# A change to a kernel

A Trainium2 kernel in raw Bass. Each change is traced through the code before it is run; then its result is given, and at the end why.

## The inputs

From the reference program:

~~~python
kernel_name = 'mk_gnn_resnorm_d1_gnn_r8_36cd62'
_drawn_inputs = setup_inputs
def setup_inputs(seed: int=0):
    np.random.seed(seed)
    _w = jnp.asarray
    def _rec_inputs():
        import jax
        import jax.numpy as jnp
        _gk = jax.random.key(seed)
        x = -0.000202 + 1 * jax.random.normal(jax.random.fold_in(_gk, 1), (12500, 128), jnp.float32)
        _s = jax.random.randint(jax.random.fold_in(_gk, 2), (100000,), 0, 12500, jnp.int32)
        _d = jax.random.randint(jax.random.fold_in(_gk, 3), (100000,), 0, 12500, jnp.int32)
        _loop = jnp.arange(12500, dtype=jnp.int32)
        src = jnp.concatenate([_s, _d, _loop])
        dst = jnp.concatenate([_d, _s, _loop])
        _o = jnp.argsort(dst, stable=True)
        src = src[_o]
        dst = dst[_o]
        edge_attr_128 = -4.21973e-05 + 0.999841 * jax.random.normal(jax.random.fold_in(_gk, 11), (212500, 128), jnp.float32)
        return (x, src, dst, edge_attr_128)
    x, src, dst, edge_attr_128 = _rec_inputs()
    def _L0_gnn_setup():
        import jax, jax.numpy as jnp
        import numpy as np
        NUM_HEADS = 8
        BN_EPS = 1e-05
        ATTN_EPS = 1e-06
        key = jax.random.key(seed)
        N, E, D = (6250, 75000, 128)
        ks = jax.random.split(key, 7)
        s = 1.0 / np.sqrt(D).astype(np.float32)
        return {'x': jax.random.normal(ks[0], (N, D), jnp.float32), 'edge_attr': jax.random.normal(ks[1], (E, D), jnp.float32), 'WQ': jax.random.normal(ks[2], (D, D), jnp.float32) * s, 'WK': jax.random.normal(ks[3], (D, D), jnp.float32) * s, 'WV': jax.random.normal(ks[4], (D, D), jnp.float32) * s, 'WE': jax.random.normal(ks[5], (D, D), jnp.float32) * s, 'bn_gamma': jnp.ones((D,), jnp.float32), 'bn_beta': jnp.zeros((D,), jnp.float32), 'edge_index': jax.random.randint(ks[6], (2, E), 0, N, dtype=jnp.int32)}
    _L0_gnn_all = _L0_gnn_setup()
    _L0_gnn_in = {k: v for k, v in _L0_gnn_all.items() if k in ('WQ', 'WK', 'WV', 'WE', 'bn_gamma', 'bn_beta')}
    del _L0_gnn_all
    return {'x': x, 'src': src, 'dst': dst, 'edge_attr_128': edge_attr_128, 'L0_gnn_WQ': _L0_gnn_in['WQ'], 'L0_gnn_WK': _L0_gnn_in['WK'], 'L0_gnn_WV': _L0_gnn_in['WV'], 'L0_gnn_WE': _L0_gnn_in['WE'], 'L0_gnn_bn_gamma': _L0_gnn_in['bn_gamma'], 'L0_gnn_bn_beta': _L0_gnn_in['bn_beta']}
def setup_inputs(seed=0):
    import zlib
    import numpy as np
    out = dict(_drawn_inputs(seed))
    spreads = {'L0_gnn_bn_gamma': (1.0, 0.2), 'L0_gnn_bn_beta': (0.0, 0.1)}
    factors = {}
    for name, (base, spread) in spreads.items():
        noise = np.random.default_rng([zlib.crc32(name.encode()), seed]).standard_normal(out[name].shape)
        drawn = base * np.exp(spread * noise) if base else spread * noise
        out[name] = jnp.asarray(drawn.astype(out[name].dtype))
    for name, factor in factors.items():
        out[name] = (out[name] * factor).astype(out[name].dtype)
    return out
~~~

## The kernel

This version passes the check below. Parts that the changes do not touch are left out, as marked.

~~~python
P = 128
HEADS = 8
TILES = 4
EG = P * TILES
WIN = 42
PARTS = 3
ROWS = WIN * PARTS
# ... lines 8 to 22 stand in the diff
SHIFT = 8
REACH = 640
HALF = 128
FAR = -(1 << 20)
E_REAL = 212500
# ... lines 28 to 30 left out
def build(nc, x, xT, src, dst, dst_rows, first, first_tiles, edgeT, wq, wk, wv, we, gamma, beta, out):
# ... lines 32 to 39 left out
    N, D = out.shape
    NX = xT.shape[1]
    NG = edgeT.shape[0] * QUAD
    NT = NG * TILES
    E = E_REAL
    DH = D // HEADS
    KV = 2 * D
    TURNS = NG // SLOTS
    LAST_TILES = -(-(E - (NG - 1) * EG) // P)
    CHUNKS = -(-N // NB)
    SWEEP = -(-N // (2 * HALF))
    NPAD = SWEEP * 2 * HALF
    LASTB = N - (TURNS - 1) * BLK
    MOST = LASTB // TILES
    ZW = BLK + REACH + WIN
    PIECE = TILES * KV
    ROOM0 = SLOTS - LIFT
# ... lines 57 to 63 stand in the diff
        def bank(name):
            return ctx.enter_context(nc.psum_tensor(name, [P, 512], F32))
        def sem(name):
            return ctx.enter_context(nc.semaphore(name))
        kv_rows = nc.dram_tensor("kv_rows", (N, KV), F32).ap()
        q_rows = nc.dram_tensor("q_rows", (NX, PARTS * D), BF16).ap()
        q_parts = q_rows.rearrange("n (k d) -> (n k) d", k=PARTS)
        rel_rows = nc.dram_tensor("rel_rows", (NG, EG), BF16).ap()
        z_far = nc.dram_tensor("z_far", (HEADS, N), F32).ap()
# ... lines 73 to 75 left out
        agg_ps = [bank(f"agg_ps{b}") for b in range(2)]
        aux_ps = bank("aux_ps")
        msg_ps = [agg_ps[b][:, 0:WIN] for b in range(2)]
        z_ps = [agg_ps[b][0:HEADS, 64:64 + WIN] for b in range(2)]
# ... lines 80 to 86 stand in the diff
        q_ps = [aux_ps, spare_ps]
        yT_ps = [spare_ps] + qe_ps + eh_ps + agg_ps + [aux_ps]
        acc = sb("acc", [P, NPAD])
        ring = sb("ring", [P, SLOTS * PIECE])
        kv = ring[:, :].rearrange("p (s j d) -> p s j d", s=SLOTS, j=TILES)
        ea = sb("ea", [P, EARS, EG])
        src_t = sb("src_t", [P, NT], I32)
        rel_t = sb("rel_t", [P, NT])
        dst_t = rel_t[:, :].bitcast(I32)
        first_t = sb("first_t", [P, NG], I32)
        ident = sb("ident", [P, P])
        centre = sb("centre", [P, P])
        ones = sb("ones", [P, 1])
        iota = sb("iota", [P, HALF])
        iota_i = sb("iota_i", [P, HALF], I32)
        minus_w = sb("minus_w", [P, 1])
        sel0 = sb("sel0", [2 * HEADS, HEADS])
        w_kv = sb("w_kv", [P, KV])
        w_q = sb("w_q", [P, D])
        we_sb = sb("we_sb", [P, D])
        gam = sb("gam", [P, 1])
# ... lines 108 to 111 left out
        inside = sb("inside", [P, 1])
        stray_i = sb("stray_i", [1, 1], I32)
# ... lines 114 to 116 left out
        onehot = sb("onehot", [P, 8, TILES, WIN])
# ... lines 118 to 124 left out
        z_live = sb("z_live", [P, ZW])
# ... lines 126 to 136 left out
        ZP = 80
        zeros = ea[0:ZP, 0:3, :].rearrange("p s e -> p (s e)")[:, 0:HEADS * N // ZP]
# ... lines 139 to 141 left out
        KVB = 8
        TP = NT // P
        dst_r = sb("dst_r", [P, NT], I32)[:, :]
        rel_r = rel_wide[:, :, :].rearrange("p s e -> p (s e)")[:, 0:NT]
        first_r, low_r, high_r, mid_r = (sb(f"{k}_r", [P, TP], I32) for k in ("first", "low", "high", "mid"))
        turn_r, lag_r, end_r = (sb(f"{k}_r", [P, TP]) for k in ("turn", "lag", "end"))
        steps_i = xq[:, BLK - WIN:BLK].bitcast(I32)
        steps = xq[:, BLK - 2 * WIN:BLK - WIN]
        tile_i = xq[:, 0:TP * TURNS].bitcast(I32)
        raw = sb("raw", [P, RAWS, EG])
        MORE = KVB - ROOM0 - RAWS
        more_raw = onehot[:, :, :, :].rearrange("p s j w -> p (s j w)")[:, 0:MORE * EG].rearrange("p (s e) -> p s e", e=EG)
        assert MORE <= AHEAD
        lift_x = [xs[:, :], z_wide[:, :, :].rearrange("p q d -> p (q d)")]
        lift_t = [spare_ps, aux_ps]
# ... lines 157 to 163 stand in the diff
        BANKS = len(yT_ps)
        PAIRS = TURNS // 2
        o_rows = ring[:, (ROOM0 - 2) * PIECE:ROOM0 * PIECE].rearrange("p (s j d) -> p s j d", s=4, j=TILES)
# ... lines 167 to 171 left out
        idx_landed = [sem(f"idx_landed{k}") for k in range(3)]
# ... lines 173 to 176 left out
        proj_low = sem("proj_low")
        proj_high = sem("proj_high")
        kv_stored = [sem(f"kv_stored{s}") for s in range(KVB)]
        setup_step = sem("setup_step")
        inside_done = sem("inside_done")
        inside_sum = sem("inside_sum")
        stray_known = sem("stray_known")
        acc_clear = sem("acc_clear")
        zeros_made = sem("zeros_made")
        z_zeroed = sem("z_zeroed")
        zps_clear = sem("zps_clear")
# ... lines 188 to 191 left out
        q_rem = sem("q_rem")
# ... lines 193 to 203 left out
        rel_made = sem("rel_made")
# ... lines 205 to 219 left out
        fin_x = sem("fin_x")
        fin_z = sem("fin_z")
        z_turned = sem("z_turned")
        z_shifted = sem("z_shifted")
        z_moved = sem("z_moved")
        zr_done = sem("zr_done")
        zw_done = sem("zw_done")
        rT_turned = sem("rT_turned")
        att_done = sem("att_done")
        h_done = sem("h_done")
# ... lines 230 to 247 left out
        st_src, st_dst, st_safe = (sb(f"st_{k}", [P, TILES], I32) for k in ("src", "dst", "safe"))
# ... lines 249 to 256 left out
        late_landed = [sem(f"late_landed{k}") for k in range(PIECES)]
# ... lines 258 to 269 left out
        def strays(eng, before, group_body, after, count_of=NG):
            eng.wait_ge(stray_known, 1)
            count = eng.value_load(stray_i[0:1, 0:1], min_val=0, max_val=E)
            with eng.If(count > 0):
                before()
                with eng.Fori(0, count_of) as g:
                    group_body(g)
                after()
        def group(t, u, k=0):
            return t + (u + k) // SLOTS, (u + k) % SLOTS, t * SLOTS + u + k
        def room_of(s):
            return (s + ROOM0) % SLOTS
# ... lines 282 to 289 left out
        def early(n, count):
            return isinstance(n, int) and n < count
# ... lines 292 to 300 left out
        def stores_into(s):
            return 16 * sum(len(pieces_of(nodes_of(c))) for c in range(s, CHUNKS, KVB))
# ... lines 303 to 314 left out
        def _(sp):
            sp.dma_start(src_t[:, 0:LIFT * TILES], src[:, 0:LIFT * TILES]).then_inc(idx_landed[0], 16)
            for k, w in enumerate((wk, wv)):
                sp.dma_start(w_kv[:, k * D:(k + 1) * D], w).then_inc(w_landed, 16)
            for k, (lo, hi) in enumerate(LOADS):
                sp.dma_start(xT_early[:, lo:hi], xT[:, lo:hi]).then_inc(x_landed[k], 16)
                if k == 1:
                    sp.wait_ge(zeros_made, 1)
                    sp.dma_start(z_far.rearrange("h n -> (h n)").rearrange("(p c) -> p c", p=ZP), zeros).then_inc(z_zeroed, 16)
# ... lines 324 to 330 left out
                if k == 2:
                    sp.dma_start(dst_t, dst).then_inc(ends_landed, 16)
                    sp.dma_start(first_t[:, :], first.rearrange("(a g) -> a g", a=1).to_broadcast([P, NG])).then_inc(ends_landed, 16)
            soon = (LIFT + SOON) * TILES
            sp.dma_start(src_t[:, LIFT * TILES:soon], src[:, LIFT * TILES:soon]).then_inc(idx_landed[1], 16)
# ... lines 336 to 339 left out
            for c in range(CHUNKS):
                s, parts = c % KVB, nodes_of(c)
                sp.wait_ge(proj_low, c + 1)
                sp.wait_ge(proj_high, c + 1)
                for lo, hi in pieces_of(parts):
                    sp.dma_start(rows_of(kv_rows, c)[lo:hi], kv[lo:hi, s, :, :]).then_inc(kv_stored[s], 16)
                if c in Q_STORES:
                    k = Q_STORES[c]
                    sp.wait_ge(q_lo, k + 1)
                    sp.dma_start(q_block(k * BLK), q_st[0:BLK // TILES, k % 2].rearrange("p j k d -> p j (k d)")).then_inc(q_stored, 16)
# ... lines 350 to 356 stand in the diff
                    sp.wait_ge(st_begun, g + 1)
                    sp.dma_start(st_ea, edgeT[ds(quad, 1), :, k * EG:(k + 1) * EG].rearrange("a d e -> (a d) e")).then_inc(st_loaded, 16)
                    for to, ends in ((st_src, src), (st_dst, dst)):
                        sp.dma_start(to[:, :], ends[:, ds(g * TILES, TILES)]).then_inc(st_loaded, 16)
            def store_far():
                sp.wait_ge(st_begun, NG + 1)
# ... lines 363 to 365 left out
            strays(sp, lambda: None, stray_loads, store_far, NG // QUAD)
            sp.wait_ge(inside_done, 1)
# ... lines 368 to 387 left out
            def load_finished_z(t, n0, size):
                sp.wait_ge(z_turned, t)
                sp.dma_start(z_live[HEADS:2 * HEADS, 0:size], z_far[:, ds(n0, size)]).then_inc(fin_z, 16)
# ... lines 391 to 393 left out
            def edge_turn(t):
                turn = t if isinstance(t, int) else None
                for u in range(SLOTS):
                    if u == 0:
                        sp.wait_ge(q_stored, 16 * (t + 2) if turn != TURNS - 1 else 16 * (TURNS + 1))
                        if turn not in (0, TURNS - 1):
                            sp.wait_ge(q_ready, t + 2)
                            sp.dma_start(xq[:, :], xT[:, ds(t * BLK + 2 * BLK, BLK)]).then_inc(xq_landed, 16)
                    if u == 8 and turn != 0:
# ... lines 403 to 408 left out
                    if u == 15 and turn not in (0, TURNS - 1):
                        sp.wait_ge(q_lo, t + 3)
# ... lines 411 to 416 stand in the diff
            edge_turn(TURNS - 1)
            for u in range(PIECES):
                if u == 0:
                    load_finished_z(TURNS, (TURNS - 1) * BLK, LASTB)
                if u == PIECES - 1:
                    load_finished_x(TURNS, (TURNS - 1) * BLK, LASTB)
                sp.wait_ge(agg_ready, NG - SLOTS + u + 1)
                lo, hi = u * PIECE, min(N, (u + 1) * PIECE)
# ... lines 425 to 432 left out
                sp.wait_ge(out_stored[s], 16 * sum(len(out_pieces(k)) for k in range(s, TURNS, 4)))
# ... lines 434 to 440 stand in the diff
            nc.gpsimd.iota(iota_i[:, :], pattern=[[1, HALF]], base=0, channel_multiplier=0).then_inc(consts_made, 1)
            nc.gpsimd.iota(steps_i, pattern=[[-PARTS, WIN]], base=-PARTS, channel_multiplier=1).then_inc(consts_made, 1)
            nc.gpsimd.iota(tile_i.rearrange("p (i w) -> p i w", w=TURNS), pattern=[[1, TP], [-SLOTS * TILES, TURNS]], base=-SLOTS * TILES, channel_multiplier=TP).then_inc(consts_made, 1)
            nc.gpsimd.iota(base_i, pattern=[[BLK, TURNS + 1], [0, SLOTS]], base=-BLK, channel_multiplier=0).then_inc(consts_made, 1)
            def stray_gathers(g):
# ... lines 446 to 454 left out
            def lift(g, landed):
                for j in range(TILES):
                    pool.indirect_dma_start(
                        out=raw_of(g, j), out_offset=None, in_=x,
                        in_offset=bass.IndirectOffsetOnAxis(ap=src_t[:, g * TILES + j:g * TILES + j + 1], axis=0),
                    ).then_inc(landed, 16)
            def strays_over():
                pool.wait_ge(st_begun, NG + 1)
                pool.wait_ge(st_stored, 16)
                for g in range(LIFT):
                    lift(g, st_gathered)
            pool.wait_ge(idx_landed[0], 16)
            for g in range(LIFT):
                if g >= 2:
                    pool.wait_ge(proj_high, PACE[g - 2])
# ... lines 470 to 479 stand in the diff
                    pool.wait_ge(idx_landed[1], 16)
                if n == LIFT + SOON:
                    pool.wait_ge(idx_landed[2], 16)
                if n >= SLOTS:
                    pool.wait_ge(agg_ready, n - SLOTS + 1)
                for j in range(tiles_of(n)):
                    pool.indirect_dma_start(
# ... lines 487 to 496 stand in the diff
                for u in range(k * BLK // PIECE, (k * BLK + size - 1) // PIECE + 1):
# ... lines 498 to 502 left out
                cut = min(max(LIFT * PIECE - k * BLK, 0), size)
                for lo, hi in ((0, cut), (cut, size)):
                    if lo < hi:
                        y_in, x_in = (a.rearrange("d (p j) -> d p j", j=TILES) for a in (y_one[:, k % 4, lo:hi], late(k * BLK + lo, k * BLK + hi)))
                        op = nc.gpsimd.tensor_tensor(by_tile[:, lo // TILES:hi // TILES, :], y_in, x_in, ALU.add)
                op.then_inc(y_done, 1)
        @block.scalar
        def _(act):
# ... lines 511 to 514 left out
            def middle(k, b, rest, parts):
                act.wait_ge(q_rem, k + 1)
                nc.scalar.copy(q_st[0:parts, b, :, 1, :], rest[0:parts]).then_inc(q_mid, 1)
            QP = BLK // TILES
            for c in range(CHUNKS):
                parts = nodes_of(c)
                act.wait_ge(proj_ready, 2 * c + 1)
                if c >= KVB:
                    act.wait_ge(kv_stored[c % KVB], 16 * (c // KVB))
                rows = kv[0:parts, c % KVB, 0:2, :].rearrange("p j d -> p (j d)")
                nc.scalar.copy(rows, proj_ps[c % 3][0][0:parts, :]).then_inc(proj_low, 1)
                if c == 1:
                    for k in range(2):
                        highest(k, k, q_ps[k], QP)
# ... lines 529 to 538 stand in the diff
                nc.scalar.copy(st_xT, aux_ps[:, :]).then_inc(st_copied, 1)
                act.wait_ge(st_clip, g + 1)
                nc.scalar.activation(score[:, 0, :], sclip[:, 1, :], ACT.Exp).then_inc(st_exp, 1)
                act.wait_ge(st_added, (g + 1) * SWEEP)
            strays(act, lambda: None, stray_activations, lambda: act.wait_ge(st_stored, 16))
            act.wait_ge(st_begun, 1)
            def place(t, u, k):
                turn, s, n = group(t, u, k)
                half = s // QUAD % (EARS // QUAD)
                if s % QUAD == 0:
                    act.wait_ge(rel_landed[half], 16 * twice(turn, s))
                if not early(n, 4):
# ... lines 551 to 553 left out
                nc.scalar.activation(ohT[:, s % 4, :], ohT[:, s % 4, :], ACT.Relu, scale=-1.0, bias=ones[0:ROWS, :]).then_inc(ohT_made, 1)
# ... lines 555 to 569 left out
            def lift_copy(g):
                act.wait_ge(lift_turned, g + 1)
                if g >= 2:
                    act.wait_ge(proj_ready, 2 * (CHUNKS + g - 1))
                nc.scalar.copy(lift_x[g % 2], lift_t[g % 2][:, :]).then_inc(lift_copied, 1)
            def lift_keep(g):
                act.wait_ge(proj_ready, 2 * (CHUNKS + g) + 1)
                if room_of(g) < KVB:
                    act.wait_ge(kv_stored[room_of(g)], stores_into(room_of(g)))
                rows = kv[:, room_of(g), 0:2, :].rearrange("p j d -> p (j d)")
                nc.scalar.copy(rows, lift_ps[g % 2][0][:, :]).then_inc(proj_low, 1)
            def late_copy(g):
                act.wait_ge(lift_turned, g + 1)
                act.wait_ge(proj_ready, 2 * (CHUNKS + g - 1))
# ... lines 584 to 589 stand in the diff
                turn = t if isinstance(t, int) else None
                left = SLOTS if turn == TURNS - 1 else 2 * SLOTS
                for u in range(SLOTS):
                    exponent(t, u)
                    if turn == 0 and u + AHEAD < LIFT:
                        late_keep(u + AHEAD)
                    if turn not in (0, TURNS - 1):
                        if u == 3:
                            highest(t + 2, 0, aux_ps, QP)
                        if u == 5:
                            middle(t + 2, 0, rest_ps, QP)
                    if turn != 0:
# ... lines 602 to 656 left out
        def _(pe):
# ... lines 658 to 663 left out
            for c in range(CHUNKS):
                parts = nodes_of(c)
                pe.wait_ge(x_landed[load_of(c)], 16)
                for half in range(2):
                    if c >= 3:
                        pe.wait_ge((proj_low, proj_high)[half], c - 2)
# ... lines 670 to 675 left out
                    for k in range(2):
                        project_q(q_ps[k], xT_early[:, k * BLK:(k + 1) * BLK], BLK)
# ... lines 678 to 688 stand in the diff
                for j in range(TILES):
                    op = pe.transpose(aux_ps[:, j * P:(j + 1) * P], st_x[:, j, :], ident[:, :])
# ... lines 691 to 706 left out
            strays(pe, lambda: None, stray_products, lambda: pe.wait_ge(st_gathered, 16 * TILES * (2 * NG + LIFT)))
# ... lines 708 to 712 left out
            def lift_turn(g):
                pe.wait_ge(kv_landed[room_of(g)], 16 * TILES)
# ... lines 715 to 719 left out
            def lift_project(g):
                pe.wait_ge(lift_copied, g + 1)
                for half in range(2):
                    if g >= 2:
                        pe.wait_ge((proj_low, proj_high)[half], CHUNKS + g - 1)
# ... lines 725 to 732 left out
            pe.wait_ge(proj_low, CHUNKS + AHEAD)
            pe.wait_ge(proj_high, CHUNKS + AHEAD)
            def late_turn(g):
                pe.wait_ge(kv_landed[room_of(g)], 16 * TILES)
                pe.wait_ge(proj_high, CHUNKS + g)
# ... lines 738 to 740 left out
            def late_project(g):
                pe.wait_ge(lift_copied, g + 1)
                for half in range(2):
                    if half == 0:
                        pe.wait_ge(proj_low, CHUNKS + g)
# ... lines 746 to 749 left out
            def spread_q(t, u, k):
                turn, s, n = group(t, u, k)
                pe.wait_ge(win_landed[s % EARS], 16 * twice(turn, s))
# ... lines 753 to 756 left out
            def edge_product(t, u, k):
                turn, s, n = group(t, u, k)
                if s % QUAD == 0:
                    pe.wait_ge(ea_landed[s // QUAD % (EARS // QUAD)], 16 * twice(turn, s))
# ... lines 761 to 787 left out
            def edge_turn(t):
                turn = t if isinstance(t, int) else None
# ... lines 790 to 834 left out
                    last = pe.matmul(yT_ps[k % BANKS][0:size // TILES, j * P:(j + 1) * P], y_sum[:, s, j * (size // TILES):(j + 1) * (size // TILES)], centre[:, :], start=True, stop=True)
                last.then_inc(yT_ready, 1)
# ... lines 837 to 842 stand in the diff
            nc.vector.memset(eps_ln[:, :], LN_EPS)
            dve.wait_ge(consts_made, 5)
            nc.vector.tensor_scalar(centre[:, :], ident[:, :], -1.0 / D, None, ALU.add)
            nc.vector.tensor_tensor(sel0[:, :], ident[0:2 * HEADS, 0:HEADS], ident[0:2 * HEADS, HEADS:2 * HEADS], ALU.add)
            nc.vector.tensor_scalar(steps, steps_i, 0.0, None, ALU.is_ge).then_inc(setup_step, 1)
            dve.wait_ge(setup_step, 1)
            nc.vector.tensor_reduce(minus_w[:, :], steps, AX.X, ALU.add).then_inc(setup_step, 1)
            dve.wait_ge(setup_step, 2)
            nc.vector.tensor_scalar(minus_w[:, :], minus_w[:, :], -1.0, None, ALU.mult)
            nc.vector.tensor_copy(iota[:, :], iota_i[:, :]).then_inc(consts_cast, 1)
            tiles = tile_i.rearrange("p (i w) -> p i w", w=TURNS)
            for k, (reached, count, lag) in enumerate(((kq, turn_r, 0), (q_rest, lag_r, (SLOTS - LAG) * TILES))):
                flags = reached[:, :, :].rearrange("p j d -> p (j d)")[:, 0:TP * TURNS].rearrange("p (i w) -> p i w", w=TURNS)
                nc.vector.tensor_scalar(flags, tiles, float(-lag), None, ALU.is_ge).then_inc(tile_step, 1)
                dve.wait_ge(tile_step, 2 * k + 1)
                nc.vector.tensor_reduce(count[:, :], flags, AX.X, ALU.add).then_inc(tile_step, 1)
            dve.wait_ge(tile_step, 4)
            nc.vector.tensor_scalar(low_r[:, :], lag_r[:, :], float(BLK), float(-BLK), ALU.mult, ALU.add).then_inc(tile_step, 1)
            nc.vector.tensor_scalar(end_r[:, :], turn_r[:, :], float(BLK), float(REACH), ALU.mult, ALU.add).then_inc(tile_step, 1)
            dve.wait_ge(tile_step, 6)
            nc.vector.tensor_scalar(high_r[:, :], end_r[:, :], float(N - WIN), None, ALU.min).then_inc(tile_step, 1)
            dve.wait_ge(wqe_landed, 32)
            nc.vector.tensor_scalar(w_q[:, :], w_q[:, :], DH ** -0.5, None, ALU.mult).then_inc(wq_scaled, 1)
            def remainder(k, b, q, rest, parts):
                dve.wait_ge(q_hi, k + 1)
                whole = q[0:parts, :].rearrange("p (j d) -> p j d", j=TILES)
                nc.vector.tensor_tensor(rest[0:parts], whole, q_st[0:parts, b, :, 0, :], ALU.subtract).then_inc(q_rem, 1)
# ... lines 870 to 872 left out
            def clear(c):
                hi = c * NB + nodes_of(c) * TILES if c < CHUNKS - 1 else NPAD
                nc.vector.memset(acc[:, c * NB:hi], 0.0).then_inc(acc_clear, 1)
            for c in range(CHUNKS):
                parts = nodes_of(c)
                dve.wait_ge(proj_ready, 2 * c + 2)
                if c >= KVB:
                    dve.wait_ge(kv_stored[c % KVB], 16 * (c // KVB))
                rows = kv[0:parts, c % KVB, 2:4, :].rearrange("p j d -> p (j d)")
                nc.vector.tensor_copy(rows, proj_ps[c % 3][1][0:parts, :]).then_inc(proj_high, 1)
                if c == 2:
                    remainder(0, 0, q_ps[0], q_rest, QP)
                    remainder(1, 1, q_ps[1], kq, QP)
# ... lines 886 to 894 stand in the diff
                if c == 6:
                    dve.wait_ge(q_ready, 3)
# ... lines 897 to 900 left out
                if c == 7:
                    dve.wait_ge(ends_landed, 32)
                    nc.vector.tensor_scalar(hi_i, base_i[:, SLOTS:SLOTS + NG], float(REACH), float(N - WIN), ALU.add, ALU.min).then_inc(setup_step, 1)
                    nc.vector.tensor_tensor(mid_i, first_t[:, :], base_i[:, SLOTS - LAG:SLOTS - LAG + NG], ALU.max).then_inc(setup_step, 1)
# ... lines 905 to 915 left out
                if c == 12:
# ... lines 917 to 919 left out
                    wide = first_r[:, :].unsqueeze(2).to_broadcast([P, TP, P])
                    nc.vector.tensor_tensor(rel_r.rearrange("p (i e) -> p i e", e=P), dst_r.rearrange("p (i e) -> p i e", e=P), wide, ALU.subtract).then_inc(rel_made, 1)
# ... lines 922 to 925 left out
                if c == 16:
# ... lines 927 to 936 stand in the diff
            dve.wait_ge(zps_clear, 4)
            dve.wait_ge(acc_clear, CHUNKS)
            def weigh(v_room, room, done):
                v = v_room.rearrange("p j (h d) -> p j h d", d=DH)
                tiles = v_room.shape[1]
                wide = room.rearrange("p (j h) -> p j h", j=tiles).unsqueeze(3).to_broadcast([P, tiles, HEADS, DH])
                nc.vector.tensor_tensor(v, v, wide, ALU.mult).then_inc(done, 1)
            def stray_clear():
                for s in range(KVB):
                    dve.wait_ge(kv_stored[s], stores_into(s))
                for g in range(LIFT):
                    dve.wait_ge(kv_landed[room_of(g)], 16 * TILES)
                nc.vector.memset(st_z, 0.0).then_inc(st_cleared, 1)
                dve.wait_ge(st_cleared, 1)
            def stray_sums(g):
# ... lines 952 to 957 left out
                nc.vector.tensor_tensor(kq[:, :, :], st_kv[:, :, 0:D], eh_ps[1][:, :].rearrange("p (j d) -> p j d", j=TILES), ALU.mult).then_inc(st_step, 1)
                dve.wait_ge(st_step, done + 1)
                nc.vector.tensor_tensor(kq[:, :, :], kq[:, :, :], eh_ps[0][:, :].rearrange("p (j d) -> p j d", j=TILES), ALU.mult).then_inc(st_step, 1)
                dve.wait_ge(st_step, done + 2)
                nc.vector.tensor_reduce(ssum[:, :], kq[:, :, :].rearrange("p j (h d) -> p (j h) d", d=DH), AX.X, ALU.add).then_inc(st_step, 1)
# ... lines 963 to 967 left out
                nc.vector.scalar_tensor_tensor(out=st_in[:, :], in0=rel, scalar=float(WIN), in1=st_low[:, :], op0=ALU.is_lt, op1=ALU.mult).then_inc(st_step, 1)
                nc.vector.tensor_scalar(st_key_hi[:, :], st_dst[:, :], 1.0, None, ALU.add).then_inc(st_step, 1)
                dve.wait_ge(st_step, done + 6)
                nc.vector.tensor_scalar(st_low[:, :], st_in[:, :], -1.0, 1.0, ALU.mult, ALU.add).then_inc(st_step, 1)
                dve.wait_ge(st_step, done + 7)
                nc.vector.tensor_tensor(st_in[:, :], st_key_hi[:, :], st_low[:, :], ALU.mult).then_inc(st_step, 1)
                dve.wait_ge(st_step, done + 8)
                KEYS = 2 * (SWEEP + 1)
                nc.vector.tensor_scalar(st_key[:, :], st_in[:, :], -1.0, None, ALU.add).then_inc(st_keyed, 1)
                nc.vector.tensor_scalar(st_key_hi[:, :], st_in[:, :], -1.0 - HALF, None, ALU.add).then_inc(st_keyed, 1)
                dve.wait_ge(st_exp, g + 1)
                weigh(st_kv[:, :, D:KV], score[:, 0, :], st_keyed)
                def sweep(v):
# ... lines 981 to 993 left out
                    for key in (st_key, st_key_hi):
                        nc.vector.tensor_scalar(key[:, :], key[:, :], -2.0 * HALF, None, ALU.add).then_inc(st_keyed, 1)
# ... lines 996 to 1000 left out
            strays(dve, stray_clear, stray_sums, lambda: dve.wait_ge(st_stored, 16))
# ... lines 1002 to 1009 left out
            def range_of(t, u, k):
                _, _, n = group(t, u, k)
                return dve.value_load(first_t[0:1, ds(n, 1)], min_val=0, max_val=N - WIN)
            def add_range(t, u, k, node):
                turn, s, n = group(t, u, k)
                dve.wait_ge(agg_ready, n + 1)
                if not early(n, 1):
                    dve.wait_ge(agg_added, n)
                place = nc.s_assert_within(node - turn * BLK + (BLK if s < SHIFT else 0), 0, ZW - WIN,
                                           skip_runtime_bounds_check_because="first was bounded on the chip to the blocks of its turn")
                nodes, heads = acc[:, ds(node, WIN)], z_live[0:HEADS, ds(place, WIN)]
                nc.vector.tensor_tensor(nodes, nodes, msg_ps[s % 2], ALU.add)
                nc.vector.tensor_tensor(heads, heads, z_ps[s % 2], ALU.add).then_inc(agg_added, 1)
            def none(width):
                return zero_ps.to_broadcast([HEADS, width])
            def move_z(t):
                dve.wait_ge(agg_added, t * SLOTS + SHIFT)
                dve.wait_ge(z_turned, t + 1)
                dve.wait_ge(z_moved, 3 * t + 2)
                nc.vector.tensor_tensor(z_live[0:HEADS, 0:BLK], z_live[0:HEADS, BLK:2 * BLK], none(BLK), ALU.add).then_inc(z_moved, 1)
                dve.wait_ge(z_moved, 3 * t + 3)
                nc.vector.tensor_tensor(z_live[0:HEADS, BLK:ZW - BLK], z_live[0:HEADS, 2 * BLK:ZW], none(ZW - 2 * BLK), ALU.add).then_inc(z_moved, 1)
                dve.wait_ge(z_moved, 3 * t + 4)
                nc.vector.memset(z_live[0:HEADS, ZW - BLK:ZW], 0.0).then_inc(z_moved, 1)
                dve.wait_ge(z_moved, 3 * t + 5)
            def z_reciprocal(t, parts):
                dve.wait_ge(z_shifted, t)
                nc.vector.reciprocal(z_rec[0:parts, :], z_eps[0:parts, :]).then_inc(zr_done, 1)
            def attend(t, n0, size):
                dve.wait_ge(rT_turned, t)
                m = acc[:, ds(n0, size)]
                nc.vector.tensor_tensor(aux_ps[:, 0:size], m, aux_ps[:, 0:size], ALU.mult).then_inc(att_done, 1)
            def add_x(t, n0, size):
                dve.wait_ge(fin_x, 16 * t)
                dve.wait_ge(att_done, t)
                nc.vector.tensor_tensor(acc[:, ds(n0, size)], aux_ps[:, 0:size], xs[:, 0:size], ALU.add).then_inc(h_done, 1)
            def measure(t, n0, size):
                dve.wait_ge(h_done, t + 1)
# ... lines 1048 to 1053 stand in the diff
                turn = t if isinstance(t, int) else None
                left = SLOTS if turn == TURNS - 1 else 2 * SLOTS
                for u in range(SLOTS):
                    go, s, n = group(t, u)
                    b = s % 2
                    room = room_of(s)
                    if early(n, LIFT):
                        dve.wait_ge(proj_low, CHUNKS + n + 1)
                        dve.wait_ge(proj_high, CHUNKS + n + 1)
# ... lines 1063 to 1068 left out
                    nc.vector.tensor_tensor(rows, kv[:, room, 0:tiles, 0:D], qe, ALU.mult).then_inc(kq_done, 1)
# ... lines 1070 to 1074 left out
                    nc.vector.tensor_tensor(rows, rows, eh, ALU.mult).then_inc(prod_done, 1)
                    dve.wait_ge(prod_done, n + 1)
                    sums = tiles * HEADS
                    nc.vector.tensor_reduce(ssum[:, 0:sums], rows.rearrange("p j (h d) -> p (j h) d", d=DH), AX.X, ALU.add).then_inc(ssum_done, 1)
                    dve.wait_ge(ssum_done, n + 1)
                    nc.vector.tensor_scalar(sclip[:, b, 0:sums], ssum[:, 0:sums], -5.0, 5.0, ALU.max, ALU.min).then_inc(clip_done, 1)
                    if not early(n, 2):
                        add_range(t, u, -2, node)
                    if u + 3 < left:
                        one_hot(t, u, 3, b)
                    dve.wait_ge(exp_done, n + 1)
                    weigh(kv[:, room, 0:tiles, D:KV], score_ps[b][:, 0:sums], msg_done)
                    if turn == 0 and u + AHEAD < LIFT:
                        late_keep(u + AHEAD)
                    if turn == 0 and u == SHIFT + 1:
                        dve.wait_ge(proj_high, CHUNKS + LIFT)
                        nc.vector.memset(zero_ps, 0.0).then_inc(z_moved, 1)
                    if turn not in (0, TURNS - 1):
                        if u == 4:
                            remainder(t + 2, 0, aux_ps, rest_ps, QP)
                        if u == 6:
                            lowest(t + 2, 0, rest_ps, QP)
                    if u == SHIFT + 1:
                        move_z(t)
                    if turn != 0:
# ... lines 1100 to 1106 left out
            for g in range(AHEAD):
                dve.wait_ge(proj_ready, 2 * (CHUNKS + g) + 2)
                if room_of(g) < KVB:
                    dve.wait_ge(kv_stored[room_of(g)], stores_into(room_of(g)))
                rows = kv[:, room_of(g), 2:4, :].rearrange("p j d -> p (j d)")
                nc.vector.tensor_copy(rows, lift_ps[g % 2][1][:, :]).then_inc(proj_high, 1)
            dve.wait_ge(lift_copied, AHEAD)
            dve.wait_ge(z_moved, 1)
            for u in range(3):
                one_hot(0, u, 0, 0)
            edge_turn(0)
            with dve.Fori(1, TURNS - 1) as t:
                edge_turn(t)
# ... lines 1120 to 1123 left out
            dve.wait_ge(agg_added, NG)
            z_reciprocal(TURNS, LASTB // TILES)
            attend(TURNS, (TURNS - 1) * BLK, LASTB)
            add_x(TURNS, (TURNS - 1) * BLK, LASTB)
            measure(TURNS, (TURNS - 1) * BLK, LASTB)
# ... lines 1129 to 1131 left out
            nc.vector.tensor_scalar(bn[:, 5:6], bn[:, 0:1], -1.0, None, ALU.mult).then_inc(bn_step, 1)
# ... lines 1133 to 1136 left out
            nc.vector.tensor_tensor(bn[:, 4:5], bn[:, 3:4], gam[:, :], ALU.mult).then_inc(bn_step, 1)
            dve.wait_ge(bn_step, 4)
            nc.vector.tensor_scalar(bn[:, 6:7], bn[:, 4:5], bn[:, 5:6], bet[:, :], ALU.mult, ALU.add).then_inc(bn_step, 1)
            def y_variance(k):
                i, half, parts = k // 2, k % 2 * TILES, size_of(k) // TILES
                dve.wait_ge(ysq_done, k + 1)
                nc.vector.tensor_reduce(ysq[0:parts, i % 2, half:half + TILES], y_sq[k % 2][0:parts, :].rearrange("p (j d) -> p j d", j=TILES), AX.X, ALU.add).then_inc(yvar_done, 1)
# ... lines 1144 to 1146 left out
            def normalise(k):
# ... lines 1148 to 1152 left out
                nc.vector.tensor_tensor(o_rows[0:parts, s], yT_ps[k % BANKS][0:parts, :].rearrange("p (j d) -> p j d", j=TILES), wide, ALU.mult).then_inc(o_done, 1)
            def add_first(k):
# ... lines 1155 to 1158 left out
                nc.vector.tensor_tensor(y_sum[:, k, 0:BLK].rearrange("d (j p) -> d p j", j=TILES), y_in, x_in, ALU.add).then_inc(y_first, 1)
# ... lines 1160 to 1174 left out
def kernel(**inputs):
# ... lines 1176 to 1179 left out
    x, src, dst, edge = (np.asarray(inputs[k]) for k in ("x", "src", "dst", "edge_attr_128"))
# ... lines 1181 to 1209 left out
~~~

## The check

Each version is built for the chip and then run in the instruction-level simulator with its race detector on. The run must end, and the outputs must be finite and agree with the reference within bounds. A version can fail by a data race, a semaphore race, a deadlock, NaN or inf, wrong values, a read of memory that it has not written, or a refusal by the build. The simulator fills memory that was never written with NaN and refuses most reads of bytes that still belong to an earlier tile.

## Change 1, to the kernel above

~~~diff
--- before.py
+++ after.py
@@ -8,15 +8,15 @@
 SLOTS = 16
 EARS = 8
 QUAD = 4
-HEAD = 1
-LIFT = 12
+HEAD = 0
+LIFT = 13
 AHEAD = 2
 SOON = 32
-RAWS = 2
-Q_STORES = {4: 0, 5: 1, 14: 2}
+RAWS = 3
+Q_STORES = {4: 0, 5: 1, 20: 2}
 FIRST = 2
 IDLE = {13: 18, 14: 6, 15: 16}
-PACE = (2, 3, 5, 7, 8, 10, 12, 15, 17, 19)
+PACE = (1, 2, 3, 5, 6, 8, 10, 12, 14, 16, 18)
 NB = 512
 BLK = 480
 LAG = 5
@@ -57,7 +57,7 @@
     PIECES = -(-N // PIECE)
     LOADS = [(0, 512), (512, 1024), (1024, 2048), (2048, 4096), (4096, 6144), (6144, 8192), (8192, 10240), (10240, N)]
     assert D == P and SLOTS % EARS == 0 and EARS % QUAD == 0 and NG % SLOTS == 0 and ROWS <= P and NT == src.shape[1] and LASTB <= NB and (N - (CHUNKS - 1) * NB) % TILES == 0
-    assert REACH + WIN <= 2 * BLK and NX == (TURNS + 1) * BLK and 0 < PIECES - LIFT < ROOM0 - 1 and LASTB % TILES == 0
+    assert REACH + WIN <= 2 * BLK and NX == (TURNS + 1) * BLK and 0 <= PIECES - LIFT < ROOM0 - 1 and LASTB % TILES == 0
     with ExitStack() as ctx:
         def sb(name, shape, dt=F32):
             return ctx.enter_context(nc.sbuf_tensor(name, shape, dt))
@@ -80,7 +80,7 @@
         zT_ps = aux_ps[:, BLK:BLK + TILES * HEADS]
         places_ps = [agg_ps[b][:, 256:256 + WIN] for b in range(2)]
         zero_ps = spare_ps[0:HEADS, 0:1]
-        in_ps = agg_ps[0][0:1, 320:321]
+        in_ps = aux_ps[0:1, 0:1]
         rest_ps = aux_ps[0:BLK // TILES, :].rearrange("p (j d) -> p j d", j=TILES)
         score_ps = [qe_ps[b][:, 0:TILES * HEADS] for b in range(2)]
         proj_ps = [agg_ps, qe_ps, eh_ps]
@@ -157,7 +157,7 @@
         lift_ps = [qe_ps, eh_ps]
         late_ps = [aux_ps, spare_ps]
         x_low = ring[:, ROOM0 * PIECE:SLOTS * PIECE]
-        x_high = ring[:, 0:(PIECES - LIFT) * PIECE]
+        x_high = ring[:, 0:max(PIECES - LIFT, 1) * PIECE]
         y_one = ea[:, 0:4, :]
         y_sum = ea[:, 4:8, :]
         y_sq = [z_wide[:, :, :].rearrange("p q d -> p (q d)"), kq[:, :, :].rearrange("p j d -> p (j d)")]
@@ -350,7 +350,6 @@
                 if c == 16:
                     sp.wait_ge(rel_made, 1)
                     sp.dma_start(rel_rows.rearrange("g e -> (g e)").rearrange("(p c) -> p c", p=P), rel_r).then_inc(rel_stored, 16)
-            sp.dma_start(src_t[:, soon:NT], src[:, soon:NT]).then_inc(idx_landed[2], 16)
             def stray_loads(quad):
                 for k in range(QUAD):
                     g = quad * QUAD + k
@@ -411,6 +410,7 @@
                         sp.dma_start(q_block(t * BLK + 2 * BLK), q_st[0:BLK // TILES, 0].rearrange("p j k d -> p j (k d)")).then_inc(q_stored, 16)
             sp.wait_ge(rel_stored, 16)
             edge_turn(0)
+            sp.dma_start(src_t[:, soon:NT], src[:, soon:NT]).then_inc(idx_landed[2], 16)
             sp.wait_ge(z_zeroed, 16)
             with sp.Fori(1, TURNS - 1) as t:
                 edge_turn(t)
@@ -434,7 +434,6 @@
         @block.gpsimd
         def _(pool):
             nc.gpsimd.memset(ident[:, :], 0.0).then_inc(ident_zero, 1)
-            nc.gpsimd.memset(zeros, 0.0).then_inc(zeros_made, 1)
             pool.wait_ge(ident_zero, 1)
             nc.gpsimd.affine_select(out=ident[:, :], in_=ident[:, :], compare_op=ALU.not_equal, fill=1.0, base=0,
                                     pattern=[[-1, P]], channel_multiplier=1).then_inc(consts_made, 1)
@@ -470,10 +469,9 @@
                 if room_of(g) == SLOTS - 2:
                     pool.wait_ge(setup_step, 5)
                 lift(g, kv_landed[room_of(g)])
-            pool.wait_ge(rel_made, 1)
-            nc.gpsimd.memset(z_live[0:HEADS, :], 0.0).then_inc(z_moved, 1)
-            for s in range(KVB):
-                pool.wait_ge(kv_stored[s], stores_into(s))
+            def table_stored():
+                for s in range(KVB):
+                    pool.wait_ge(kv_stored[s], stores_into(s))
             def gather(n):
                 s = room_of(n % SLOTS)
                 if n == LIFT:
@@ -487,10 +485,9 @@
                         out=kv[:, s, j, :], out_offset=None, in_=kv_rows,
                         in_offset=bass.IndirectOffsetOnAxis(ap=src_t[:, n * TILES + j:n * TILES + j + 1], axis=0),
                     ).then_inc(kv_landed[s], 16)
-            for n in range(LIFT, LIFT + HEAD):
-                gather(n)
-            strays(pool, lambda: None, stray_gathers, strays_over)
-            for n in range(LIFT + HEAD, NG):
+            strays(pool, table_stored, stray_gathers, strays_over)
+            table_stored()
+            for n in range(LIFT, NG):
                 gather(n)
             for k in range(FIRST, TURNS):
                 size = size_of(k)
@@ -529,10 +526,10 @@
                 if c == 2:
                     middle(0, 0, q_rest, QP)
                     middle(1, 1, kq, QP)
-                if c == 9:
+                if c == 14:
                     act.wait_ge(q_stored, 32)
                     highest(2, 0, aux_ps, QP)
-                if c == 11:
+                if c == 16:
                     middle(2, 0, q_rest, QP)
             def stray_activations(g):
                 act.wait_ge(st_turned, g + 1)
@@ -584,6 +581,8 @@
                 nc.scalar.copy(lift_x[g % 2], spare_ps[:, :]).then_inc(lift_copied, 1)
             def late_keep(g):
                 act.wait_ge(proj_ready, 2 * (CHUNKS + g) + 1)
+                if room_of(g) < KVB:
+                    act.wait_ge(kv_stored[room_of(g)], stores_into(room_of(g)))
                 rows = kv[:, room_of(g), 0:2, :].rearrange("p j d -> p (j d)")
                 nc.scalar.copy(rows, late_ps[0][:, :]).then_inc(proj_low, 1)
             def edge_turn(t):
@@ -678,11 +677,12 @@
                 if c == 4:
                     pe.wait_ge(q_rem, 1)
                     project_q(aux_ps, xT_early[:, 2 * BLK:3 * BLK], BLK)
+                if c == 20:
+                    pe.wait_ge(inside_done, 1)
+                    pe.wait_ge(q_rem, 3)
+                    pe.matmul(in_ps, ones[:, :], inside[:, :], start=True, stop=True).then_inc(inside_sum, 1)
             pe.wait_ge(proj_low, CHUNKS)
             pe.wait_ge(proj_high, CHUNKS)
-            pe.wait_ge(inside_done, 1)
-            pe.wait_ge(q_rem, 3)
-            pe.matmul(in_ps, ones[:, :], inside[:, :], start=True, stop=True).then_inc(inside_sum, 1)
             def stray_products(g):
                 pe.wait_ge(st_loaded, 48 * (g + 1))
                 pe.wait_ge(st_gathered, 16 * 2 * TILES * (g + 1))
@@ -837,6 +837,7 @@
         @block.vector
         def _(dve):
             QP = BLK // TILES
+            nc.vector.memset(zeros, 0.0).then_inc(zeros_made, 1)
             nc.vector.memset(ones[:, :], 1.0)
             nc.vector.memset(eps_attn[:, :], ATTN_EPS)
             nc.vector.memset(eps_bn[:, :], BN_EPS)
@@ -886,9 +887,9 @@
                 if c == 3:
                     lowest(0, 0, q_rest, QP)
                     lowest(1, 1, kq, QP)
-                if c == 10:
+                if c == 15:
                     remainder(2, 0, aux_ps, q_rest, QP)
-                if c == 12:
+                if c == 17:
                     lowest(2, 0, q_rest, QP)
                 if c == 2:
                     dve.wait_ge(q_ready, 2)
@@ -927,10 +928,13 @@
                     dve.wait_ge(setup_step, 7)
                     nc.vector.scalar_tensor_tensor(out=both, in0=rel_t[:, :], scalar=float(WIN), in1=low,
                                                    op0=ALU.is_lt, op1=ALU.mult, accum_out=inside[:, :]).then_inc(inside_done, 1)
+                if c == 21:
+                    dve.wait_ge(inside_sum, 1)
+                    nc.vector.tensor_scalar(stray_i[:, :], in_ps, -1.0, float(E), ALU.mult, ALU.add).then_inc(stray_known, 1)
+                if c == 18:
+                    nc.vector.memset(z_live[0:HEADS, :], 0.0).then_inc(z_moved, 1)
             clear(CHUNKS - 2)
             clear(CHUNKS - 1)
-            dve.wait_ge(inside_sum, 1)
-            nc.vector.tensor_scalar(stray_i[:, :], in_ps, -1.0, float(E), ALU.mult, ALU.add).then_inc(stray_known, 1)
             for b in range(2):
                 nc.vector.memset(z_ps[b], 0.0).then_inc(zps_clear, 1)
                 nc.vector.tensor_copy(places_ps[b], iota[:, 0:WIN]).then_inc(zps_clear, 1)
@@ -1048,6 +1052,8 @@
                 nc.vector.bn_stats(hstat[:, ds(t - 1, 1), :].rearrange("p a s -> p (a s)"), acc[:, ds(n0, size)]).then_inc(hstat_done, 1)
             def late_keep(g):
                 dve.wait_ge(proj_ready, 2 * (CHUNKS + g) + 2)
+                if room_of(g) < KVB:
+                    dve.wait_ge(kv_stored[room_of(g)], stores_into(room_of(g)))
                 rows = kv[:, room_of(g), 2:4, :].rearrange("p j d -> p (j d)")
                 nc.vector.tensor_copy(rows, late_ps[1][:, :]).then_inc(proj_high, 1)
             def edge_turn(t):
~~~

### Trace

1. The diff in order:
 - Constants: `HEAD` 1→0, `LIFT` 12→13, `RAWS` 2→3, the q store of block 2 moves from chunk 14 to 20, and `PACE` gets eleven entries.
 - An assert now admits `PIECES - LIFT == 0`.
 - `in_ps` moves from bank `agg_ps[0]` to `aux_ps[0:1, 0:1]`.
 - `x_high` gets a minimum length of one piece.
 - SP: the `src_t[:, soon:NT]` load (`idx_landed[2]`) moves behind `edge_turn(0)`.
 - Pool: the `zeros` memset, the `rel_made` wait and the `z_live` memset go, `table_stored` becomes a function, and gathers start at `LIFT`, after `strays`.
 - ACT: `highest`/`middle` of block 2 move to chunks 14/16, and `late_keep` gains a `kv_stored` wait.
 - PE: the `in_ps` matmul moves into chunk 20.
 - DVE: it takes the `zeros` memset, `remainder`/`lowest` at chunks 15/17, the `stray_i` write at chunk 21 and the `z_live` memset at chunk 18. Its `late_keep` gains a `kv_stored` wait.

2. Sizes. N = 12500, so `CHUNKS` = 25. PIECE = 1024, so `PIECES` = 13. NG = 416 and TURNS = 26. `ROOM0` = 16 − 13 = 3, and the assert reads 0 <= 0 < 2, which holds. `PACE[g - 2]` for g = 2..12 needs indices 0..10, and the list has 11. `MORE` = 8 − 3 − 3 = 2 <= `AHEAD`, as before. These close.

3. Ring views. `x_low` is rooms 3..15, 13312 columns, which covers 12500. `o_rows` is columns 1024..3071, rooms 1 and 2, the rooms of the last groups s = 14 and 15. `x_high` is room 0 and does not overlap `o_rows`. `cut = min(13312 - k*480, size)` is always `size`, so the second range is empty. The body of `late` is left out. `raw` grows by 2 KiB per partition, and the SBUF total cannot be formed from the printed lines.

4. `zeros` on DVE. It is 80 partitions by 1250 floats within `ea[.., 0:3, :]` (1536). VectorE may write SBUF, and the memset is the first printed DVE instruction. SP waits `zeros_made` 1 before reading it. Closed.

5. `in_ps` in `aux_ps`. Could PE overwrite block 2's q while ACT or DVE still reads it? PE waits `q_rem` 3, and the third `remainder` (DVE chunk 15) itself waited `q_hi` 3, so both readers are past. DVE reads the sum at chunk 21, before it signals `proj_high` 25, and PE waits `proj_high` 25 before the later uses of the bank. Does it cycle? PE at chunk 20 needs `inside_done`, placed on DVE at an earlier chunk as far as the printed lines show, and DVE's `inside_sum` wait at chunk 21 needs only PE's chunk 20. It does not.

6. q block 2. ACT waits `q_stored` 32, which the stores at chunks 4 and 5 supply. DVE takes the remainder at 15, ACT the middle at 16, DVE the lowest at 17, and SP stores at 20 after `q_lo` 3. The semaphore order holds. What `q_rest` shares its bytes with is left out, as is part of the chunk 16 work.

7. `z_live`. The memset now runs on DVE at chunk 18, after that queue's own `rel_made` work. It gives `z_moved` 1, which DVE waits for before the edges. The next increment is the `zero_ps` memset in turn 0, giving 2, and `move_z(0)` waits for 2. The count is intact, provided that memset is reached.

8. The late `src_t` load. `soon` = (13 + 32)·4 = 180 columns, that is groups 0..44. Pool first needs `idx_landed[2]` at n = 45. Turn 0 on SP concerns groups 0..15, so it does not depend on gather 45. No cycle shows in the printed lines.

9. Gathers. Groups 13, 14 and 15 go to rooms 0, 1 and 2 after `table_stored()`, so the table's stores have left those rooms. Groups 2, 3 and 4 are late lifts into rooms 5, 6 and 7, below KVB = 8. The new `kv_stored` waits in both `late_keep` functions cover them, and SP has issued all those stores before its edge turns.

10. Every wait that uses `LIFT` has to be counted again. In DVE's edge turn the order is: `if turn == 0 and u + AHEAD < LIFT: late_keep(u + AHEAD)`, then `if turn == 0 and u == SHIFT + 1: dve.wait_ge(proj_high, CHUNKS + LIFT)`, then the `zero_ps` memset. Is that value reached by u = 9?
 - The chunk loop gives `proj_high` = 25.
 - `for g in range(AHEAD)` gives 27.
 - Turn 0, u = 0: `late_keep(2)` gives 28.
 - u = 5: `late_keep(7)` gives 33.
 - u = 9: `late_keep(11)` gives 37.
 - The wait at u = 9 asks for 25 + 13 = 38.
 - The 38th increment is in `late_keep(12)`, issued at u = 10 on the same DVE queue, behind the wait.

11. Check against the old constants: `LIFT` = 12 asks for 37, and `late_keep(11)` at u = 9 has just given 37, so the old code passes exactly. `SHIFT` stays 8 and `AHEAD` stays 2. Could another engine supply the missing increment? The printed ACT code increments `proj_low` only: `lift_keep` and `late_keep` both end in `.then_inc(proj_low, 1)`. Every printed `proj_high` increment is a DVE copy out of the upper-half bank, one per chunk or lift group, and `early(n, LIFT)` waits `proj_high, CHUNKS + n + 1`, which confirms one per group. Group 12's increment therefore belongs to u = 10.

12. Consequence. DVE stops at group 9 with `proj_high` = 37. It adds no further ranges and makes no further messages or one-hots. PE, ACT, SP and Pool run on until they need DVE and then stop. The Trainium skill lists an unsatisfiable set of semaphore waits as a cause of a kernel-level hang.

13. Weighing. The unseen aliases of `q_rest` and the unseen SBUF total are only possibilities. The self-wait in step 10 is met on every schedule and depends on no data. Nothing printed produces wrong values or a race before it. The forecast is a hang in turn 0, at u = 9, on the vector queue.

Verdict before the run: it deadlocks (chance of passing: 3 in 100).

### Result

The version failed with a data race.

~~~text
RaceCondition: Single-core race (core 0)
WRITE(agg_ps1) without proper synchronization with prior op READ(agg_ps1) which is DVE instruction #83, but this WRITE is only synchronized with DVE instructions through #76.
Prior Instruction I-9849 : DVE TensorCopy wait:S[kv_stored0]>=48 out=[dt.float32@ring_set+512:[[16384, 53], [1, 512]]] in=[dt.float32@agg_ps1_set:[[512, 53], [1, 512]]]  update:S[proj_high]++1
Current Instruction I-9855 : DVE Memset out=[dt.float32@agg_ps1_set+64:[[512, 8], [1, 42]]] mode=Const constant=0  update:S[zps_clear]++1
~~~

## Trying a fix

The prior read is DVE's `proj_high` copy of chunk 24: 24 % 3 selects `agg_ps`, and its `kv_stored0` wait is 16 * (24 // 8) = 48. The current write is `nc.vector.memset(z_ps[b], 0.0)` for b = 1. No wait covers that copy. Formerly `inside_sum` stood before the memset, and PE signalled it only after both projection counts reached `CHUNKS`; moving it to chunks 20 and 21 removed that ordering. The same slip leaves ACT's chunk 24 read of `agg_ps[0]` uncovered. The repair must wait for both counts before the loop.

Step 10 already found a further fault: `proj_high` 38 is awaited at u = 9 with only 37 given. `late_keep(12)` follows at u = 10, but `add_range` there needs `move_z` before it. The zero column therefore must leave `spare_ps`; its own SBUF column needs no such wait.

~~~diff
--- before.py
+++ after.py
@@ -80,5 +80,4 @@
         zT_ps = aux_ps[:, BLK:BLK + TILES * HEADS]
         places_ps = [agg_ps[b][:, 256:256 + WIN] for b in range(2)]
-        zero_ps = spare_ps[0:HEADS, 0:1]
         in_ps = aux_ps[0:1, 0:1]
         rest_ps = aux_ps[0:BLK // TILES, :].rearrange("p (j d) -> p j d", j=TILES)
@@ -112,4 +111,5 @@
         inside = sb("inside", [P, 1])
         stray_i = sb("stray_i", [1, 1], I32)
+        zero_ps = sb("zero_col", [HEADS, 1])[:, :]
         q_win = sb("q_win", [ROWS, EARS, D], BF16)
         rel_wide = sb("rel_wide", [P, EARS // QUAD, QUAD * EG], BF16)
@@ -936,4 +936,6 @@
             clear(CHUNKS - 2)
             clear(CHUNKS - 1)
+            dve.wait_ge(proj_low, CHUNKS)
+            dve.wait_ge(proj_high, CHUNKS)
             for b in range(2):
                 nc.vector.memset(z_ps[b], 0.0).then_inc(zps_clear, 1)
@@ -1094,5 +1096,4 @@
                         late_keep(u + AHEAD)
                     if turn == 0 and u == SHIFT + 1:
-                        dve.wait_ge(proj_high, CHUNKS + LIFT)
                         nc.vector.memset(zero_ps, 0.0).then_inc(z_moved, 1)
                     if turn not in (0, TURNS - 1):
~~~

Both final reads of the `agg_ps` banks now precede the clears, and later increments of the two counts follow the awaited ones on their own queues. The zero column has no tie to the late lifts, while `z_moved` keeps every count and `move_z` keeps its place. It costs one small SBUF column against an unseen total. Left-out lines that assume `LIFT` = 12, or share bytes with `q_rest`, could still hide a fault, so a pass is likely but not certain. Chance of passing: 66 in 100.

The patched version passed the check.

The run confirms that the two waits remove the reported race and that the check ends without a hang; the patched version was not run on a chip. It cures the fault by real ordering. DVE gives up starting the bank clears before the last chunk's copies end; the rest of the change stays. No run tested the zero-column hunks alone. "The zero column therefore must leave `spare_ps`" is too strong: a one-input operation in `move_z` would need no zero column.

## Why change 1 failed

The check's rule, read from the message for these two DVE instructions, is that a write over bytes that an earlier instruction reads must be ordered after that read, here by a wait or an explicit drain, also when both run on one engine. Before the change the `inside_sum` wait carried the completion of every projection copy to the clears.

For the named pair, harm on the chip is unlikely (inferred): other DVE instructions, the two clears among them, stand between the copy and the memset. The Trainium skill's VectorE page does not call the DRAIN a data-visibility fence, but it measured that one intervening DVE op removed the stale same-engine reads. Those were reads after writes, while this pair is a write after a read. ACT's read of `agg_ps[0]` against the DVE memset of `z_ps[0]` is different. The Trainium skill's PSUM page makes two engines on one bank and quadrant at the same time an error. The message does not name this pair; it is read from the printed lines, and whether the two meet depends on timing that no run shows.

The trace in hindsight. Step 5 went wrong. It followed the moved `in_ps` matmul and asked only about `aux_ps` and a cycle. It never asked what the removed `dve.wait_ge(inside_sum, 1)` had ordered behind it, although the diff shows the writes of `z_ps[b]` and `places_ps[b]` as the next lines, and `proj_ps = [agg_ps, qe_ps, eh_ps]` shows which banks the chunks read. Step 13's "Nothing printed produces wrong values or a race before it" is therefore false.

Steps 10 and 11 recount correctly. That hang is a real second fault by the printed code, but it lies in turn 0, after the race, and no run showed it. The patched version does not have it: the wait is gone, and the memset at u = 9 still gives `z_moved` 2 for `move_z(0)`. The ranking took the later fault as the first met.

To carry over. When a wait moves earlier on an engine, list the instructions that stood behind it and the completions its increment carried from the signalling engine, then check that each reused PSUM bank or SBUF buffer is still ordered after its last reader on every engine, the writer's own included.
